# A change to a kernel

A Trainium2 kernel in raw Bass. Each change is traced through the code before it is run; then its result is given, and at the end why.

## The inputs

The reference program's inputs, by name, type and shape:

~~~text
x: float32 [6250, 64]
src: int32 [206250]
dst: int32 [206250]
edge_type_8: int32 [206250]
edge_weight: float32 [206250]
L0_gnn_conv_W: float32 [4, 64, 64]
L0_gnn_conv_b: float32 [4, 64]
L0_gnn_att_W: float32 [4, 1, 128]
L0_gnn_conv_nw: float32 [4, 64]
L0_gnn_conv_nb: float32 [4, 64]
L0_gnn_hid_W: float32 [4, 64, 64]
L0_gnn_hid_b: float32 [4, 64]
L0_gnn_hid_nw: float32 [4, 64]
L0_gnn_hid_nb: float32 [4, 64]
L1_gnn_head_w: float32 [64]
L1_gnn_head_b: float32 [1]
L1_gnn_tail_w: float32 [64]
L1_gnn_tail_b: float32 [1]
L1_gnn_rel_w: float32 [8]
L2_gnn_W1_root: float32 [64, 64]
L2_gnn_W1_rel: float32 [64, 64]
L2_gnn_b1: float32 [64]
L2_gnn_W2_root: float32 [64, 64]
L2_gnn_W2_rel: float32 [64, 64]
L2_gnn_b2: float32 [64]
~~~

## The kernel

This version passes the check below. Parts that the changes do not touch are left out, as marked.

~~~python
from contextlib import ExitStack
import concourse.bass as bass
from concourse import mybir
F32 = mybir.dt.float32
BF16 = mybir.dt.bfloat16
U8 = mybir.dt.uint8
FP8 = mybir.dt.float8e4
I32 = mybir.dt.int32
U16 = mybir.dt.uint16
ALU = mybir.AluOpType
ACT = mybir.ActivationFunctionType
AX = mybir.AxisListType.X
P = 128
N = 6250
F = 64
E = 206250
NB = -(-N // P)
NP = NB * P
LAST = N - (NB - 1) * P
TT = -(-E // P)
TF = 1620
EP = P * TF
LAYERS = 4
# ... lines 24 to 28 left out
NBK = CH // PB
TC = 108
LO = 112
H1 = 7
H2 = 8
HI = H1 * H2
BELOW = -2.0 ** 126
MID = 40
WIN = P
KC = 64
NCHUNK = TT * P // KC
NREC = EP // KC
KCOL = -(-NREC // P)
NRB = 74
NDB = NRB // 2
UC = 8
GU = KC // UC
HC = 2 * UC
HS = P // HC
PART = 4
EVERY = PART // 4
MIXED = (NB - 1) // PART * EVERY + 1
NWT = -(-NDB // 4)
NOROW = 100.0
# ... lines 53 to 58 left out
CAP = 1.0e38
SATURATED = 6.0e37
LEAST = 1.0e-37
# ... lines 62 to 65 left out
PARTS = [(0, 14), (14, 28), (28, 40), (40, NB)]
# ... lines 67 to 71 left out
def gnn(nc, x_in, src, dst, etype, eweight, conv_W, conv_b, att_W, conv_nw, conv_nb, hid_W, hid_b, hid_nw, hid_nb,
        head_w, head_b, tail_w, tail_b, rel_w, W1_root, W1_rel, b1, W2_root, W2_rel, b2, out):
    with ExitStack() as ctx:
        def sb(name, shape, dt=F32):
            return ctx.enter_context(nc.sbuf_tensor(name, shape, dt))
        def sem(name):
            return ctx.enter_context(nc.semaphore(name))
        def dram(name, shape, dt=F32):
            return nc.dram_tensor(name, shape, dt, kind="Internal").ap()
        src_pad = dram("src_pad", (EP,), I32)
        dst_pad = dram("dst_pad", (EP,), I32)
        ety_pad = dram("ety_pad", (EP,), I32)
        ew_pad = dram("ew_pad", (EP,))
        digit_rows = dram("digit_rows", (3, TF, P), U8)
# ... lines 86 to 91 stand in the diff
        lo_d = dram("lo_d", (EP,), U8)
        hi_d = dram("hi_d", (EP,), U8)
        d16_d = dram("d16_d", (EP,), U16)
        rec_d = dram("rec_d", (NREC, 4 * KC), U8)
        adj_d = dram("adj_d", (NRB, P, NB * P), U8)
        cw_d = dram("cw_d", (2, NDB, P, 5 * P), BF16)
        pads = [(src_pad, src), (dst_pad, dst), (ety_pad, etype), (ew_pad, eweight)]
        space = sb("space", [P, 41276])
        X = sb("X", [P, NB, F])
        V = sb("V", [P, NB, F])
        arena = space[:, 0:19360]
        flats = space[:, 19360:22600].rearrange("p (a t) -> p a t", a=2)
        cont = space[:, 22600:24220]
        reset = space[:, 24220:25840]
        U = space[:, 25840:34988]
        xT = space[:, 34988:41276]
        ident = sb("ident", [P, P])
# ... lines 109 to 113 left out
        ends = sb("ends", [P, NB], I32)
# ... lines 115 to 122 left out
        gath = sb("gath", [P, NB])
        small = sb("small", [P, 6, NB])
        lastc = sb("lastc", [P, 1])
        row_a = sb("row_a", [1, P])
        row_b = sb("row_b", [1, P + 1])
        rowc = sb("rowc", [1, 4, P])
# ... lines 129 to 150 left out
        half_rec = sb("half_rec", [P, NRB], I32)
# ... lines 152 to 156 left out
        VF = V[:, :, :].rearrange("p j f -> p (j f)")
        SQ = flats[:, :, :].rearrange("p a t -> p (a t)")[:, 0:NB * F].rearrange("p (j f) -> p j f", f=F)
        peF, zF = flats[:, 0, :], flats[:, 1, :]
        junk = VF[:, 1400:1400 + TF]
        relF = reset[:, :]
        def view(at, n, dt=F32):
            v = arena[:, at:at + n]
            return v if dt == F32 else v.bitcast(dt)
        at = 0
# ... lines 166 to 168 left out
        at = 4 * TF
# ... lines 170 to 179 left out
        assert at + TT + OR * CH * P // 4 <= 19360 and at + 3 * (TF // TC) * P <= 19360
        recs = view(3456, NRB * KC)
        lo_row = view(8192, NRB * KC // 2, BF16)
# ... lines 183 to 189 stand in the diff
        ohlo = space[:, at:at + HC * P].bitcast(BF16).rearrange("p (r s a e) -> p r s a e", r=2, a=P, e=2); at += HC * P
        ohhi = space[:, at:at + HC * NB].bitcast(BF16).rearrange("p (r s a e) -> p r s a e", r=2, a=NB, e=2); at += HC * NB
# ... lines 192 to 205 stand in the diff
        adj8 = view(at, 2 * NB * P // 4, U8).rearrange("p (h x) -> p h x", h=2); at += 2 * NB * P // 4
        adjb = view(at, 2 * NB * P // 2, BF16).rearrange("p (h x) -> p h x", h=2); at += 2 * NB * P // 2
# ... lines 208 to 215 left out
        def share(at, n, dt=F32):
            v = U[:, at:at + n]
            return v if dt == F32 else v.bitcast(dt)
# ... lines 219 to 225 left out
        d16 = share(6780 + TF // 2, TF // 2, U16)
        keylo = share(6780, KCOL * P // 2, BF16).rearrange("p (k a) -> p k a", a=P)
        keyhi = share(1920, KCOL * NRB // 2, BF16).rearrange("p (k a) -> p k a", a=NRB)
        at = 1920 + KCOL * NRB // 2
# ... lines 230 to 235 stand in the diff
        onesc = share(at, NRB); at += NRB
        run = share(at, 4 * NRB).rearrange("p (s b) -> p s b", s=4); at += 4 * NRB
        assert at <= 3840
        rec8 = recs.bitcast(U8).rearrange("p (b e) -> p b e", e=4 * KC)
        rec_lo, rec_hi = rec8[:, :, 0:KC], rec8[:, :, KC:2 * KC]
        rec_dst = recs.bitcast(U16).rearrange("p (b e) -> p b e", e=2 * KC)[:, :, KC:2 * KC]
        psum = ctx.enter_context(nc.psum_tensor("psum", [P, 8, 512], F32))
        pb = [psum[:, i, :] for i in range(8)]
# ... lines 244 to 264 left out
        last_ready = sem("last_ready"); row_psum = sem("row_psum"); crow_ready = sem("crow_ready")
        col_psum = sem("col_psum")
        logit_ready = sem("logit_ready"); exp_ready = sem("exp_ready")
        scan_ready = sem("scan_ready"); scan_stored = sem("scan_stored"); ends_gathered = [sem(f"ends_gathered{g}") for g in range(len(PARTS))]
# ... lines 269 to 274 left out
        at_psum = sem("at_psum"); at_read = sem("at_read")
        enc_ready = sem("enc_ready"); enc_stored = sem("enc_stored"); rec_stored = sem("rec_stored")
        keyz = sem("keyz"); key_loaded = sem("key_loaded"); key_onehot = sem("key_onehot"); key_psum = sem("key_psum")
        key_present = sem("key_present"); run_psum = sem("run_psum"); slot_ready = sem("slot_ready"); slot_psum = sem("slot_psum")
# ... lines 279 to 286 stand in the diff
        spot_ready = sem("spot_ready"); spotted = sem("spotted"); summed = sem("summed"); half_summed = sem("half_summed")
        adj_stored = [sem("adj_stored0"), sem("adj_stored1")]
# ... lines 289 to 300 left out
        def _(sp):
            sp.wait_ge(padz, 2)
            for k, (pad, full) in enumerate(pads):
# ... lines 304 to 308 left out
                elif k == 3:
                    sp.dma_start(pad[E:EP].rearrange("(a b) -> a b", a=10), fill.bitcast(F32)).then_inc(padded, 16)
                else:
                    sp.dma_start(pad[E:EP].rearrange("(a b) -> a b", a=10), fill).then_inc(padded, 16)
# ... lines 313 to 396 left out
            def scan_out(n, tile):
                sp.wait_ge(scan_ready, n + 1)
                sp.dma_start(scans_d.rearrange("(p t) a -> p (t a)", t=TF), tile).then_inc(scan_stored, 16)
            for k in range(LAYERS):
# ... lines 401 to 405 left out
                if k == 0:
                    sp.wait_ge(slot_ready, 1)
                    with nc.allow_non_contiguous_dma(reason="columns of halves of blocks"):
                        for table, halves in ((slot_rec, half_rec), (slot_dst, half_dst)):
                            for b in range(2):
                                for w in range(2):
                                    sp.dma_start(halves[KC * b:KC * b + KC, w:NRB:2], table[KC * w:KC * w + KC, b:NRB:2]).then_inc(half_moved, 16)
                if k == 1:
                    sp.wait_ge(code_read, CODES)
                    for n in range(2):
                        for which, tile in ((0, loT), (1, hiT)):
                            sp.dma_start(cw_d[n, :, :, which * P:(which + 1) * P].rearrange("d p x -> p d x"),
                                         tile.rearrange("p (d x) -> p d x", x=P)).then_inc(codes_stored, 16)
                if k == 2:
                    sp.wait_ge(w_kept, 1)
                    sp.dma_start(cw_d[1, :, :, 2 * P:5 * P].rearrange("d p x -> p d x"),
                                 w_keep.rearrange("p (d t) k c -> p d (t k c)", d=NDB)).then_inc(w_stored, 16)
                    sp.wait_ge(w_stored, 16)
                    sp.dma_start(etyI, ety_pad.rearrange("(p t) -> p t", t=TF)).then_inc(ety_loaded, 16)
# ... lines 425 to 430 left out
            sp.dma_start(xin[0:LAST, NB - 1, :], tail).then_inc(x_back, 16)
            sp.wait_ge(x_ready, 2 * LAYERS + 2)
# ... lines 433 to 457 stand in the diff
                        sp.wait_ge(adj_made, i * (4 * GU) + (2 * h + b + 1) * GU)
                        sp.sem_inc(sp_ok, 1)
                        at = slice(4 * i + 2 * h + b, 4 * i + 2 * h + b + 1) if isinstance(i, int) else bass.ds(i * 4 + (2 * h + b), 1)
                        sp.dma_start(adj_d[at].rearrange("b p x -> (b p) x"), adj[:, b, :, :].rearrange("p a s -> p (a s)")).then_inc(adj_stored[b], 16)
                if more:
# ... lines 463 to 469 stand in the diff
                        pair(n, i, h)
                pair(n, NDB // 2 - 1, 0)
# ... lines 472 to 478 stand in the diff
                    if n == 0:
# ... lines 480 to 485 left out
                with sp.Fori(1, NRB // 2) as i:
                    for h in range(2):
# ... lines 488 to 490 left out
                        sp.dma_start(adj8[:, h, :], adj_d[bass.ds(i * 2 + h, 1)].rearrange("b p x -> (b p) x")).then_inc(adj_loaded[h], 16)
# ... lines 492 to 497 left out
            sp.dma_start(V[:, :, :], x_d.rearrange("(j p) f -> p j f", p=P)).then_inc(x_back, 16)
# ... lines 499 to 506 left out
        def _(pool):
# ... lines 508 to 527 left out
            def scatter_heads(n):
# ... lines 529 to 531 left out
                for j in range(HI):
                    nc.gpsimd.indirect_dma_start(out=heads_d, out_offset=bass.IndirectOffsetOnAxis(ap=heads_at[0:LO, j:j + 1], axis=0),
                                                 in_=spread[0:LO, j:j + 1], in_offset=None).then_inc(heads_done, 16)
            def gather_ends(n, stored):
                pool.wait_ge(scan_stored, 16 * stored)
                for g, (lo, hi) in enumerate(PARTS):
                    for j in range(lo, hi):
                        nc.gpsimd.indirect_dma_start(out=gath[:, j:j + 1], out_offset=None, in_=scans_d,
                                                     in_offset=bass.IndirectOffsetOnAxis(ap=ends[:, j:j + 1], axis=0)).then_inc(ends_gathered[g], 16)
            def gather_chunks(out, table, each, lo=0, hi=NRB):
                for b in range(lo, hi):
                    nc.gpsimd.indirect_dma_start(out=out[:, b * each:(b + 1) * each], out_offset=None, in_=table,
                                                 in_offset=bass.IndirectOffsetOnAxis(ap=half_rec[:, b:b + 1], axis=0)).then_inc(
                                                     rec_rows if table is rec_d else weight_rows[b // 8], 16)
# ... lines 546 to 549 left out
            for k in range(LAYERS):
# ... lines 551 to 559 left out
                    records(0, NRB // 2)
# ... lines 561 to 569 stand in the diff
            nc.gpsimd.memset(xT[F:F + 1, :], 1.0).then_inc(ones_back, 1)
        @block.scalar
        def _(act):
            act.wait_ge(memz, 3)
            for c in range(TF // TC):
                act.wait_ge(low_psum, c + 1)
                nc.scalar.copy(srcR[:, c * P:(c + 1) * P], tb[c % 2][0:TC, 0:P]).then_inc(low_copied, 1)
            for g in range(4):
                act.wait_ge(bb_psum, g + 1)
                nc.scalar.copy(base_bc[:, g * (TT // 4):(g + 1) * (TT // 4)], pb[g][:, 0:TT // 4]).then_inc(bb_copied, 1)
            turned = [0]
            def copy_xt(lo, hi):
                for j in range(lo, hi, 4):
# ... lines 583 to 585 left out
                    nc.scalar.copy(xT[0:F, j * P:j * P + n], tb[(turned[0] - 1) % 2][0:F, 0:n]).then_inc(xt_copied, 1)
# ... lines 587 to 589 left out
            for j in range(NB):
                if j >= 1:
                    act.wait_ge(counted, j)
                nc.scalar.activation(signs, base_bc, ACT.Sign, bias=gath[:, j:j + 1], scale=-1.0,
                                     accum_out=small[:, 0, j:j + 1]).then_inc(counted, 1)
            act.wait_ge(rp_copied, 1)
            nc.scalar.dma_start(rowptr_d[0:NP].rearrange("(j p) -> j p", p=P), rowbox[0:NB, 0, :]).then_inc(rp_stored, 16)
# ... lines 597 to 642 left out
            nc.scalar.activation(peF, peF, ACT.Exp).then_inc(exp_ready, 1)
            def pair(n, i, h, unit=True, mix=True, put=True):
                D = i * 2 + (n * NDB + h)
                fixed = isinstance(i, int)
                for k in range(2 * GU):
                    b, c = k // GU, (k % GU) * UC
                    if unit:
                        u = i * (4 * GU) + (n * NDB * 2 * GU + h * 2 * GU + k + 1)
                        if n == 0:
                            if k % GU == 0 and not (fixed and i == 0 and h == 0):
                                act.wait_ge(adj_stored[b], i * 32 + 16 * h)
                            act.wait_ge(adj_psum, u)
                            nc.scalar.copy(adj[:, b, :, :].rearrange("p a (w s) -> p w a s", w=2)[:, :, :, c:c + UC],
                                           psum[:, 0:2, 0:UC * NB].rearrange("p w (s a) -> p w a s", a=NB)).then_inc(adj_made, 1)
                        act.wait_ge(wgt_psum, u)
                        if k == 0 and (n or not fixed or 2 * i + h > 1):
                            act.wait_ge(mixed, D - 1)
                        nc.scalar.copy(A[:, h, :, b * P:(b + 1) * P].rearrange("p a (w s) -> p w a s", w=2)[:, :, :, c:c + UC],
# ... lines 661 to 669 stand in the diff
                            act.wait_ge(slot_rows, D - 1)
                        act.wait_ge(mixed, D)
                        nc.scalar.copy(rowT[:, 1 - h, :], pb[6][:, 0:2 * P]).then_inc(rowt_ready, 1)
            def weighted_sum(n):
                pair(n, 0, 0, mix=False, put=False)
                pair(n, 0, 1, put=False)
                with act.Fori(1, NDB // 2) as i:
                    for h in range(2):
                        pair(n, i, h)
# ... lines 679 to 687 stand in the diff
                if before >= 2 or n:
                    act.wait_ge(applied, q * 4 + (n * NRB + r - 1))
                if load:
                    act.wait_ge(adj_loaded[r % 2], q * 32 + 16 * (n * (NRB // 2) + r // 2 + 1))
                    nc.scalar.copy(adjb[:, r % 2, 0:HALF], adj8[:, r % 2, 0:HALF]).then_inc(cast_act, 1)
# ... lines 693 to 709 left out
        def _(pe):
            pe.wait_ge(identz, 2)
            pe.wait_ge(loaded, 16 * NLOAD)
            for l in range(LAYERS):
                mm = nc.tensor.matmul(pb[4][0:F + 1, 2 * l:2 * l + 2], convw[:, l, :], attw[:, l, :], start=True, stop=True)
            for l in range(LAYERS):
                mm = nc.tensor.transpose(pb[5][0:F + 1, l * F:(l + 1) * F], hidw[:, l, :], ident[0:F, 0:F])
            for l in range(2):
                mm = nc.tensor.transpose(pb[5][0:F + 1, (LAYERS + l) * F:(LAYERS + l + 1) * F], rootw[:, l, :], ident[0:F, 0:F])
# ... lines 719 to 847 left out
            def products(n, weights, more):
                for g in range(NMG):
                    if g >= 6:
                        pe.wait_ge(mm_read, n * NMG + g - 5)
                    for j in range(8 * g, min(8 * g + 8, NB)):
                        o = pb[g % 6][:, (j - 8 * g) * F:(j - 8 * g + 1) * F]
                        nc.tensor.matmul(o, xT[0:F + 1, j * P:(j + 1) * P], weights, start=True, stop=False)
                        mm = nc.tensor.matmul(o, acc[0:F, j * P:(j + 1) * P], more, start=False, stop=True)
                    mm.then_inc(mm_psum, 1)
            def slots():
                pe.wait_ge(key_onehot, 1)
                for k in range(KCOL):
                    mm = nc.tensor.matmul(pb[5][:, 0:NRB], keylo[:, k, :], keyhi[:, k, :], start=(k == 0), stop=(k == KCOL - 1))
                mm.then_inc(key_psum, 1)
# ... lines 862 to 866 left out
            def codes():
                pe.wait_ge(lo_rows, 1)
                pe.wait_ge(hi_rows, 1)
                for g in range(CODES):
                    if g >= 4:
                        pe.wait_ge(code_read, g - 3)
                    row = lo_row if g % 2 == 0 else hi_row
                    for q in range(8 * (g // 2), min(8 * (g // 2) + 8, NDB)):
# ... lines 875 to 892 stand in the diff
            scalars(0)
            for k in range(LAYERS):
# ... lines 895 to 902 left out
                    slots()
# ... lines 904 to 917 stand in the diff
                early = k if isinstance(i, int) and n + i + h == 0 else 2
                ring = (k // 2) % 2
                if n == 0:
# ... lines 921 to 924 left out
                    for c in range(UC):
                        col = (k % 2) * UC + c
                        for w in range(2):
                            lo, hi = KC * w, KC * w + KC
                            mm = nc.tensor.matmul(psum[:, w, c * NB:(c + 1) * NB], ohlo[lo:hi, ring, col // 2, :, col % 2],
                                                  ohhi[lo:hi, ring, col // 2, :, col % 2], start=True, stop=True)
                    mm.then_inc(adj_psum, 1)
# ... lines 932 to 935 left out
                for c in range(UC):
                    col = (k % 2) * UC + c
                    for r in range(3):
                        for w in range(2):
                            lo, hi = KC * w, KC * w + KC
                            mm = nc.tensor.matmul(psum[:, 2 + 2 * (k % 2) + w, c * NB:(c + 1) * NB], ohlo[lo:hi, ring, col // 2, :, col % 2],
                                                  ohw[lo:hi, ring, r, col // 2, :, col % 2], start=(r == 0), stop=(r == 2))
# ... lines 943 to 963 stand in the diff
                        done = (k + 1) // EVERY * PART
                        for a in range(done - PART, min(done, NB)) if (k + 1) % EVERY == 0 else range(done, NB) if k == MIXED - 1 else ():
                            half = F * (a % 2)
                            mm = nc.tensor.matmul(pb[6][half:half + F, 0:2 * P], X[:, a, :], A[:, 1 - h, a, :], start=(a < 2), stop=(a >= NB - 2))
                        if k == MIXED - 1:
                            mm.then_inc(mixed, 1)
                    if mix and k == MIXED + 1:
                        pe.wait_ge(rowt_ready, D)
                        if put:
                            pe.wait_ge(summed, D - 1)
# ... lines 974 to 980 stand in the diff
                    for h in range(2):
                        pair(n, i, h)
                pair(n, NDB // 2, 0)
                pair(n, NDB // 2, 1, unit=False)
                pair(n, NDB // 2 + 1, 0, unit=False, mix=False)
            def block_step(n, q, r, before, load=True):
                if load:
# ... lines 988 to 991 left out
                    for a in range(NB):
                        mm = nc.tensor.matmul(pb[r % 2][:, 0:3 * F].rearrange("p (k f) -> p k f", k=3), adjb[:, r % 2, a * P:(a + 1) * P],
                                              pieces[:, :, a * F:(a + 1) * F], start=(a == 0), stop=(a == NB - 1))
                    mm.then_inc(applied, 1)
# ... lines 996 to 1002 left out
            def blocks(n):
# ... lines 1004 to 1009 left out
                for r in range(3):
# ... lines 1011 to 1023 stand in the diff
            for n in range(2):
                transpose_x(2 * LAYERS + 1 + n)
                blocks(n)
# ... lines 1027 to 1034 left out
        def _(dve):
            count = [0]
            def link(ins):
                count[0] += 1
                ins.then_inc(link_done, 1)
                dve.wait_ge(link_done, count[0])
# ... lines 1041 to 1048 left out
            nc.vector.tensor_scalar(ident[:, :], iota_row[:, 0:P], iota_col[:, 0:1], None, ALU.is_equal).then_inc(identz, 2)
# ... lines 1050 to 1174 left out
            def bc(v, lo, hi):
                return v[:, lo:hi].unsqueeze(2).to_broadcast([P, hi - lo, F])
# ... lines 1177 to 1193 left out
            def rmsnorm(l, which, lo, hi):
# ... lines 1195 to 1200 left out
                ins = nc.vector.tensor_tensor(X[:, lo:hi, :], v, b, ALU.add)
                ins.then_inc(x_ready if hi == NB else part_ready, 1)
            def layernorm():
                link(nc.vector.tensor_reduce(small[:, 4, :], V[:, :, :], AX, ALU.add))
                link(nc.vector.tensor_scalar(small[:, 4, :], small[:, 4, :], 1.0 / F, None, ALU.mult))
                link(nc.vector.tensor_tensor(V[:, :, :], V[:, :, :], bc(small[:, 4, :], 0, NB), ALU.subtract))
                ask()
                scale_rows(0, NB)
# ... lines 1209 to 1217 stand in the diff
                link(nc.vector.memset(row_b[:, P:P + 1] if back else row_b[:, 0:1], first))
                nc.vector.tensor_tensor_scan(way(row_b[:, 1 - back:P + 1 - back], back), way(row, back), way(row_a[:, :], back), first, op0,
                                             op1).then_inc(crow_ready, 1)
            def scan_on(n, tile, data, factors, op0, op1, back=0):
# ... lines 1222 to 1229 stand in the diff
                table_of(k)
                base = k * NCH
# ... lines 1232 to 1244 left out
                    two_picks(i)
                dve.wait_ge(pick_read, base + NCH)
# ... lines 1247 to 1286 stand in the diff
            def slots():
                dve.wait_ge(key_loaded, 32)
# ... lines 1289 to 1329 left out
            for k in range(LAYERS):
# ... lines 1331 to 1337 left out
                nc.vector.tensor_scalar(peF, peF, TOP, None, ALU.min).then_inc(logit_ready, 1)
                dve.wait_ge(exp_ready, k + 1)
                link(nc.vector.scalar_tensor_tensor(peF, peF, TINY, peF, ALU.is_ge, ALU.mult))
                scan(2 * k + 1, zF, peF, reset[:, :], rowc[:, 1, :], ALU.min, ALU.add, 0.0).then_inc(scan_ready, 1)
                if k == 0:
                    slots()
                if k == 1:
                    dve.wait_ge(rec_rows, 16 * NRB)
                    dve.wait_ge(half_moved, 128)
                    hi3 = hi_row.rearrange("p (b e) -> p b e", e=KC)
# ... lines 1348 to 1354 stand in the diff
                def convolved(g):
                    lo, hi = PARTS[g]
# ... lines 1357 to 1366 left out
                def hidden(g):
# ... lines 1368 to 1371 left out
                    nc.vector.scalar_tensor_tensor(V[:, lo:hi, :], p, 0.0, X[:, lo:hi, :], ALU.max, ALU.add).then_inc(part_read, 1)
# ... lines 1373 to 1395 left out
            link(scan(2 * LAYERS + 2, reset[:, :], peF, reset[:, :], rowc[:, 3, :], ALU.add, ALU.max, -CAP, back=1))
            link(nc.vector.tensor_tensor(zF, zF, reset[:, :], ALU.max))
            link(nc.vector.tensor_tensor(peF, peF, zF, ALU.subtract))
# ... lines 1399 to 1405 stand in the diff
            def onehots_of_step(n, i, h, t):
                done = i * (2 * HS) + (n * NDB * HS + h * HS + t)
# ... lines 1408 to 1412 left out
                if t == 0:
                    dve.wait_ge(cw_loaded[h], i * 16 + 16 * (n * (NDB // 2 + 1 - h) + 1))
                if not (isinstance(i, int) and n + i + h == 0 and t < 2):
                    dve.wait_ge(wgt_psum, i * (4 * GU) + 2 * (n * NDB * HS + h * HS + t - 1))
# ... lines 1417 to 1436 stand in the diff
                            else:
                                ins.then_inc(summed, 1)
                    if mix and t == 5:
                        for b in range(2):
                            block = bass.ds(i * 4 + (2 * h - 2 + b), 1) if not isinstance(i, int) else slice(4 * i + 2 * h - 2 + b, 4 * i + 2 * h - 1 + b)
                            ins = nc.vector.tensor_scalar(spot[:, 1 - h, b, :], iota_row[:, :], slot_rel[:, block], None, ALU.is_equal)
                        ins.then_inc(spot_ready, 1)
            def bases_of(i, count=4):
                return nc.values_load_multi_w_load_instructions(slot_base[0:1, bass.ds(i * 4 - 4, count)], engines=[mybir.EngineType.DVE],
# ... lines 1446 to 1451 stand in the diff
                    bases = bases_of(i)
# ... lines 1453 to 1474 stand in the diff
                if scale:
                    link(nc.vector.tensor_tensor(V[:, :, :], V[:, :, :], X[:, :, :], ALU.add))
            from_acc(0, True)
            layernorm()
            def block_step(n, q, r, before, load=True, row=True):
# ... lines 1480 to 1484 left out
                if row and before >= 2:
                    if before >= 4:
                        dve.wait_ge(placed, q * 4 + (n * NRB + r - 3))
                    nc.vector.tensor_reduce(rowsum[:, r % 2, :], thirds[r % 2], AX, ALU.add).then_inc(row_ready, 1)
# ... lines 1489 to 1493 left out
                if before >= 3:
                    o = (r - 3) % 4
                    first = nc.vector.value_load(slot_base[0:1, bass.ds(q * 4 + (r - 3), 1)], min_val=0, max_val=N - 1)
                    dve.wait_ge(placed, q * 4 + (n * NRB + r - 2))
                    win = acc[0:F, bass.ds(first, WIN)]
                    nc.vector.tensor_tensor(win, pb[2 + o][0:F, 0:P], win, ALU.add).then_inc(merged, 1)
                    dve.wait_ge(merged, q * 4 + (n * NRB + r - 2))
            def blocks(n):
# ... lines 1502 to 1557 left out
~~~

## The check

Each version is built for the chip and then run in the instruction-level simulator with its race detector on. The run must end, and the outputs must be finite and agree with the reference within bounds. A version can fail by a data race, a semaphore race, a deadlock, NaN or inf, wrong values, a read of memory that it has not written, or a refusal by the build. The simulator fills memory that was never written with NaN and refuses most reads of bytes that still belong to an earlier tile.

## Change 1, to the kernel above

~~~diff
--- before.py
+++ after.py
@@ -86,6 +86,7 @@
         onehots = dram("onehots", (NCH, P, CH * P), U8)
         heads_d = dram("heads_d", (EP, 1))
         scans_d = dram("scans_d", (EP, 1))
+        sums_d = dram("sums_d", (EP, 1))
         rowptr_d = dram("rowptr_d", (LO * HI + 16,))
         x_d = dram("x_d", (NP, F))
         rel_d = dram("rel_d", (P, TF))
@@ -183,7 +184,7 @@
         hi_row = view(10560, NRB * KC // 2, BF16)
         wrow = view(12928, NRB * KC)
         w_keep = view(3456, 3 * NRB * KC // 2, BF16).rearrange("p (t k c) -> p t k c", k=3, c=HC)
-        acc = arena[0:F + 1, 0:NP + WIN]
+        acc = arena[0:F, 0:NP + WIN]
         at = NP + WIN
         A = space[:, at:at + 4 * NB * P].rearrange("p (h a s) -> p h a s", h=2, s=2 * P); at += 4 * NB * P
         cw = space[:, at:at + 5 * P].bitcast(BF16).rearrange("p (h x) -> p h x", h=2); at += 5 * P
@@ -192,14 +193,12 @@
         ohw = space[:, at:at + 3 * HC * NB].bitcast(BF16).rearrange("p (r k s a e) -> p r k s a e", r=2, k=3, a=NB, e=2); at += 3 * HC * NB
         adj = space[:, at:at + NP // 2].bitcast(U8).rearrange("p (h a s) -> p h a s", h=2, s=P); at += NP // 2
         assert at <= 41276
-        w_cols = space[:, 23148:30252].bitcast(BF16).rearrange("p (t k c) -> p t k c", k=3, c=HC)
         loT = space[:, 30252:32620].bitcast(BF16)
         hiT = space[:, 32620:34988].bitcast(BF16)
         rowT = VF[:, 0:4 * P].rearrange("p (h x) -> p h x", h=2)
-        slots2 = VF[:, 4 * P:4 * P + 4 * (F + 1)].rearrange("p (h b x) -> p h b x", h=2, b=2)
+        slots2 = VF[:, 4 * P:4 * P + 4 * F].rearrange("p (h b x) -> p h b x", h=2, b=2)
         spot = VF[:, 8 * P + 4:12 * P + 4].rearrange("p (h b x) -> p h b x", h=2, b=2)
-        denom_half = VF[:, 2800:2800 + NRB]
-        denom = VF[:, 2874:2874 + NRB]
+        w_pair = VF[:, 2800:2800 + 2 * P].rearrange("p (h x) -> p h x", h=2)
         digits = VF[:, 1540:1540 + P].bitcast(BF16).rearrange("p (a e) -> p a e", e=2)
         w_left = VF[:, 1700:1700 + 1024].rearrange("p (h x) -> p h x", h=2)
         at = NP + WIN
@@ -230,6 +229,7 @@
         keyf = share(at, KCOL); at += KCOL
         keyi = share(at, 2 * KCOL, I32).rearrange("p (s k) -> p s k", s=2); at += 2 * KCOL
         keyb = share(at, KCOL, BF16).rearrange("p (s k) -> p s k", s=2); at += KCOL
+        sum_scan = share(3840, TF)
         upto = share(at, P // 2, BF16); at += P // 2
         every = share(at, P // 2, BF16); at += P // 2
         present = share(at, NRB // 2, BF16); at += NRB // 2
@@ -279,8 +279,8 @@
         rec_rows = sem("rec_rows"); lo_rows = sem("lo_rows"); hi_rows = sem("hi_rows")
         code_psum = sem("code_psum"); code_read = sem("code_read")
         half_moved = sem("half_moved"); weight_rows = [sem(f"weight_rows{q}") for q in range(NWT)]; wt_psum = sem("wt_psum"); wt_split = sem("wt_split")
-        wt_masked = sem("wt_masked"); denom_ready = sem("denom_ready"); denom_moved = sem("denom_moved"); denom_put = sem("denom_put")
-        w_kept = sem("w_kept"); codes_stored = sem("codes_stored"); w_stored = sem("w_stored"); w_split = sem("w_split"); w_first = sem("w_first"); w_rest = sem("w_rest"); cw_loaded = [sem("cw_loaded0"), sem("cw_loaded1")]
+        pair_rows = [sem("pair_rows0"), sem("pair_rows1")]; pair_psum = sem("pair_psum"); pair_step = sem("pair_step"); sums_stored = sem("sums_stored"); sums_gathered = sem("sums_gathered")
+        w_kept = sem("w_kept"); codes_stored = sem("codes_stored"); w_stored = sem("w_stored"); cw_loaded = [sem("cw_loaded0"), sem("cw_loaded1")]
         hi_made = sem("hi_made"); codes_ready = sem("codes_ready"); hot_ready = sem("hot_ready")
         adj_psum = sem("adj_psum"); adj_made = sem("adj_made"); wgt_psum = sem("wgt_psum"); wgt_made = sem("wgt_made")
         mixed = sem("mixed"); rowt_ready = sem("rowt_ready"); slot_rows = sem("slot_rows"); slots_copied = sem("slots_copied")
@@ -433,25 +433,11 @@
             sp.wait_ge(tile_saved, 16)
             sp.dma_start(relF, rel_d).then_inc(x_back, 16)
             pick_loads(LAYERS)
-            scan_out(LAYERS, peF)
-            sp.wait_ge(denom_ready, 1)
-            with nc.allow_non_contiguous_dma(reason="columns of halves of blocks"):
-                for b in range(2):
-                    for w in range(2):
-                        sp.dma_start(denom[KC * w:KC * w + KC, b:NRB:2], denom_half[KC * b:KC * b + KC, w:NRB:2]).then_inc(denom_moved, 16)
-            for q in range(NWT):
-                sp.wait_ge(w_split, q + 1)
-                lo, hi = 4 * q, min(4 * q + 4, NDB)
-                sp.dma_start(cw_d[0, lo:hi, :, 2 * P:5 * P].rearrange("d p x -> p d x"),
-                             w_cols[:, lo * HS:hi * HS, :, :].rearrange("p (d t) k c -> p d (t k c)", t=HS)).then_inc(w_rest if q else w_first, 16)
+            codes_of = [2 * P, 5 * P]
             def codes_in(n):
-                if n == 0:
-                    sp.wait_ge(codes_stored, 64)
-                    sp.wait_ge(w_first, 16)
-                else:
-                    sp.wait_ge(w_stored, 16)
+                sp.wait_ge(w_stored if n else codes_stored, 16 if n else 64)
                 for h in range(2):
-                    sp.dma_start(cw[:, h, :], cw_d[n, h]).then_inc(cw_loaded[h], 16)
+                    sp.dma_start(cw[:, h, 0:codes_of[n]], cw_d[n, h, :, 0:codes_of[n]]).then_inc(cw_loaded[h], 16)
             def pair(n, i, h, more=True):
                 if n == 0:
                     for b in range(2):
@@ -463,7 +449,7 @@
                     sp.wait_ge(hot_ready, i * (2 * HS) + (n * NDB * HS + (h + 1) * HS))
                     sp.sem_inc(sp_ok, 1)
                     at = slice(2 * i + h + 2, 2 * i + h + 3) if isinstance(i, int) else bass.ds(i * 2 + (h + 2), 1)
-                    sp.dma_start(cw[:, h, :], cw_d[n, at].rearrange("d p x -> (d p) x")).then_inc(cw_loaded[h], 16)
+                    sp.dma_start(cw[:, h, 0:codes_of[n]], cw_d[n, at, :, 0:codes_of[n]].rearrange("d p x -> (d p) x")).then_inc(cw_loaded[h], 16)
             def pairs(n):
                 with sp.Fori(0, NDB // 2 - 1) as i:
                     for h in range(2):
@@ -472,7 +458,9 @@
                 pair(n, NDB // 2 - 1, 1, more=False)
                 pair(n, NDB // 2, 0, more=False)
             codes_in(0)
-            sp.wait_ge(w_rest, 16 * (NWT - 1))
+            scan_out(LAYERS, peF)
+            sp.wait_ge(scan_ready, LAYERS + 2)
+            sp.dma_start(sums_d.rearrange("(p t) a -> p (t a)", t=TF), zF).then_inc(sums_stored, 16)
             pairs(0)
             def apply_loads(n):
                 for h in range(2):
@@ -561,9 +549,19 @@
                 if k == 1:
                     weights_of_edges(0, NRB // 2)
             scatter_heads(LAYERS)
-            pool.wait_ge(wt_psum, NWT)
             pool.wait_ge(scan_stored, 16 * (LAYERS + 1))
-            gather_chunks(wrow, scans_d.rearrange("(c e) a -> c (e a)", e=KC), KC)
+            for d in range(NDB):
+                if d >= 2:
+                    pool.wait_ge(pair_psum, d - 1)
+                for b in range(2):
+                    nc.gpsimd.indirect_dma_start(out=w_pair[:, d % 2, b * KC:(b + 1) * KC], out_offset=None,
+                                                 in_=scans_d.rearrange("(c e) a -> c (e a)", e=KC),
+                                                 in_offset=bass.IndirectOffsetOnAxis(ap=half_rec[:, 2 * d + b:2 * d + b + 1], axis=0)).then_inc(pair_rows[d % 2], 16)
+                if d == 1:
+                    pool.wait_ge(sums_stored, 16)
+                for j in range(7 * (d - 1), 7 * d) if 1 <= d <= NB // 7 else ():
+                    nc.gpsimd.indirect_dma_start(out=gath[:, j:j + 1], out_offset=None, in_=sums_d,
+                                                 in_offset=bass.IndirectOffsetOnAxis(ap=ends[:, j:j + 1], axis=0)).then_inc(sums_gathered, 16)
             for h in range(2):
                 pool.wait_ge(adj_stored[h], 16 * NDB)
             pool.wait_ge(summed, NDB)
@@ -661,9 +659,6 @@
                                        psum[:, 2 + 2 * (k % 2):4 + 2 * (k % 2), 0:UC * NB].rearrange("p w (s a) -> p w a s", a=NB)).then_inc(wgt_made, 1)
                     if put and k == 0:
                         act.wait_ge(slot_rows, D - 1)
-                        if n == 0:
-                            two = slice(4 * i + 2 * h - 4, 4 * i + 2 * h - 2) if fixed else bass.ds(i * 4 + (2 * h - 4), 2)
-                            nc.scalar.copy(slots2[:, h, :, F], denom[:, two]).then_inc(denom_put, 1)
                         nc.scalar.copy(slots2[:, h, :, 0:F], pb[7][:, 0:P].rearrange("p (b x) -> p b x", b=2)).then_inc(slots_copied, 1)
                     if mix and k == MIXED:
                         if n or not fixed or 2 * i + h > 1:
@@ -679,9 +674,8 @@
                 pair(n, NDB // 2, 0)
                 pair(n, NDB // 2, 1, unit=False)
                 pair(n, NDB // 2 + 1, 0, unit=False, mix=False)
-            act.wait_ge(w_first, 16)
-            act.wait_ge(w_rest, 16 * (NWT - 1))
-            act.wait_ge(denom_moved, 64)
+            act.wait_ge(scan_stored, 16 * (LAYERS + 1))
+            act.wait_ge(sums_stored, 16)
             weighted_sum(0)
             root_all()
             def block_step(n, q, r, before, load=True):
@@ -875,18 +869,15 @@
                         mm = nc.tensor.transpose(pb[g % 4].bitcast(BF16)[:, (q % 8) * P:(q % 8 + 1) * P], row[:, q * P:(q + 1) * P], ident_bf[:, :])
                     mm.then_inc(code_psum, 1)
                 pe.wait_ge(code_read, CODES)
-            def weights(n):
+            def weights():
                 for q in range(NWT):
-                    if n:
-                        pe.wait_ge(wt_masked, q + 1)
-                    else:
-                        pe.wait_ge(weight_rows[q], 16 * (min(8 * q + 8, NRB) - 8 * q))
+                    pe.wait_ge(weight_rows[q], 16 * (min(8 * q + 8, NRB) - 8 * q))
                     if q >= 4:
-                        pe.wait_ge(wt_split, n * NWT + q - 3)
+                        pe.wait_ge(wt_split, q - 3)
                     for j in range(4 * q, min(4 * q + 4, NDB)):
                         mm = nc.tensor.transpose(pb[q % 4][:, (j - 4 * q) * P:(j - 4 * q + 1) * P], wrow[:, j * P:(j + 1) * P], ident[:, :])
                     mm.then_inc(wt_psum, 1)
-                pe.wait_ge(wt_split, (n + 1) * NWT)
+                pe.wait_ge(wt_split, NWT)
             pe.wait_ge(bb_copied, 4)
             transpose_x(0)
             pe.wait_ge(xt_init, 2)
@@ -904,14 +895,13 @@
                 if k == 1:
                     codes()
                 if k == 2:
-                    weights(0)
+                    weights()
                 tail_of_layer(k)
             transpose_x(2 * LAYERS)
             scalars(LAYERS)
             pick(LAYERS)
-            for n in range(1, 3):
+            for n in range(1, 4):
                 carries(2 * LAYERS + n, back=int(n == 2))
-            weights(1)
             def products_of_unit(n, i, h, k):
                 u = i * (4 * GU) + (n * NDB * 2 * GU + h * 2 * GU + k + 1)
                 hot = i * (2 * HS) + (n * NDB * HS + h * HS + k // 2 + 1)
@@ -943,21 +933,20 @@
                 mm.then_inc(wgt_psum, 1)
             def pair(n, i, h, unit=True, mix=True, put=True):
                 D = i * 2 + (n * NDB + h)
-                M = F + 1 if n == 0 else F
                 for k in range(2 * GU):
                     if unit:
                         products_of_unit(n, i, h, k)
                     if put and k == 2:
-                        if n == 0:
-                            pe.wait_ge(denom_put, D - 1)
                         pe.wait_ge(slots_copied, D - 1)
                         pe.wait_ge(spot_ready, D - 1)
                         for b in range(2):
                             there = pb[7][:, (2 + b) * P:(3 + b) * P]
-                            mm = nc.tensor.matmul(there[0:M, :], slots2[:, h, b, 0:M], spot[:, h, b, :], start=True, stop=True)
+                            mm = nc.tensor.matmul(there[0:F, :], slots2[:, h, b, :], spot[:, h, b, :], start=True, stop=True)
                         mm.then_inc(spotted, 1)
                     if mix and k < MIXED:
                         if k == 0:
+                            if n == 0 and 2 <= D + 1 < NDB:
+                                pe.wait_ge(pair_step, 5 * (D + 1) + 1)
                             pe.wait_ge(wgt_made, i * (4 * GU) + (n * NDB * 2 * GU + h * 2 * GU))
                             if n or not isinstance(i, int) or 2 * i + h > 1:
                                 pe.wait_ge(rowt_ready, D - 1)
@@ -974,7 +963,15 @@
                         for b in range(2):
                             mm = nc.tensor.matmul(pb[7][:, b * F:(b + 1) * F], rowT[:, 1 - h, b * P:(b + 1) * P], fold[:, :], start=True, stop=True)
                         mm.then_inc(slot_rows, 1)
+                    if n == 0 and k == MIXED + 1 and D + 2 < NDB:
+                        turn_weights(D + 2)
+            def turn_weights(d):
+                pe.wait_ge(pair_rows[d % 2], 32 * (d // 2 + 1))
+                nc.tensor.transpose(pb[6][:, (2 + d % 2) * P:(3 + d % 2) * P], w_pair[:, d % 2, :], ident[:, :]).then_inc(pair_psum, 1)
             def weighted_sum(n):
+                if n == 0:
+                    turn_weights(0)
+                    turn_weights(1)
                 pair(n, 0, 0, mix=False, put=False)
                 pair(n, 0, 1, put=False)
                 for i in range(1, NDB // 2):
@@ -1011,13 +1008,12 @@
                     block_step(n, NRB // 4, r, 5, load=r < 2)
             def acc_rows(n):
                 pe.wait_ge(summed, (n + 1) * NDB)
-                M = F + 1 if n == 0 else F
                 for g in range(NB // 7):
                     if g >= 6:
                         pe.wait_ge(at_read, n * (NB // 7) + g - 5)
                     for j in range(7):
-                        mm = nc.tensor.transpose(pb[g % 6][:, j * M:(j + 1) * M], acc[0:M, (7 * g + j) * P:(7 * g + j + 1) * P],
-                                                 ident[0:M, 0:M])
+                        mm = nc.tensor.transpose(pb[g % 6][:, j * F:(j + 1) * F], acc[0:F, (7 * g + j) * P:(7 * g + j + 1) * P],
+                                                 ident[0:F, 0:F])
                     mm.then_inc(at_psum, 1)
             weighted_sum(0)
             acc_rows(0)
@@ -1209,9 +1205,9 @@
                 nc.vector.tensor_tensor(X[:, :, :], V[:, :, :], bc(small[:, 3, :], 0, NB), ALU.mult).then_inc(x_ready, 1)
             def way(a, back):
                 return a[:, ::-1] if back else a
-            def scan_rows(data, factors, op0, op1, first, back=0):
-                link(nc.vector.tensor_tensor_scan(junk, way(factors, back), way(data, back), first, op0, op1))
-                nc.vector.tensor_copy(lastc[:, :], junk[:, TF - 1:TF]).then_inc(last_ready, 1)
+            def scan_rows(data, factors, op0, op1, first, back=0, local=junk):
+                link(nc.vector.tensor_tensor_scan(local, way(factors, back), way(data, back), first, op0, op1))
+                nc.vector.tensor_copy(lastc[:, :], local[:, TF - 1:TF]).then_inc(last_ready, 1)
             def scan_carries(n, row, op0, op1, first, back=0):
                 dve.wait_ge(row_psum, n + 3)
                 link(nc.vector.tensor_copy(row_a[:, :], tb[0][0:1, 0:P]))
@@ -1222,8 +1218,8 @@
                 dve.wait_ge(col_psum, n + 1)
                 link(nc.vector.tensor_copy(carry[:, :], tb[1][:, 0:1]))
                 return nc.vector.tensor_tensor_scan(way(tile, back), way(factors, back), way(data, back), carry[:, 0:1], op0, op1)
-            def scan(n, tile, data, factors, row, op0, op1, first, back=0):
-                scan_rows(data, factors, op0, op1, first, back)
+            def scan(n, tile, data, factors, row, op0, op1, first, back=0, local=junk):
+                scan_rows(data, factors, op0, op1, first, back, local)
                 scan_carries(n, row, op0, op1, first, back)
                 return scan_on(n, tile, data, factors, op0, op1, back)
             def pick(k):
@@ -1247,40 +1243,21 @@
             def spread_heads(n, event):
                 dve.wait_ge(heads_loaded, 16 * (event + 2))
                 link(scan(n, zF, zF, cont[:, :], rowc[:, 0, :], ALU.mult, ALU.add, 0.0))
-            def weights(n):
-                def columns_of(q):
-                    return slice(4 * q * P, min(4 * q + 4, NDB) * P)
-                def mask(q):
-                    cols = columns_of(q)
-                    dve.wait_ge(weight_rows[q], 32 * (min(8 * q + 8, NRB) - 8 * q))
-                    nc.vector.scalar_tensor_tensor(wrow[:, cols], hi_row[:, cols], NOROW / 2, wrow[:, cols], ALU.is_lt, ALU.mult).then_inc(wt_masked, 1)
-                    dve.wait_ge(wt_masked, q + 1)
-                    each = wrow[:, cols].rearrange("p (c e) -> p c e", e=KC)
-                    ins = nc.vector.tensor_reduce(denom_half[:, 8 * q:min(8 * q + 8, NRB)], each, AX, ALU.add)
-                    if q == NWT - 1:
-                        ins.then_inc(denom_ready, 1)
-                out = w_cols if n else w_keep
-                if n:
-                    mask(0)
+            def weights():
                 for q in range(NWT):
-                    cols = columns_of(q)
+                    cols = slice(4 * q * P, min(4 * q + 4, NDB) * P)
                     wide = cols.stop - cols.start
                     rest_of = w_left[:, q % 2, 0:wide]
-                    if n and q + 1 < NWT:
-                        mask(q + 1)
-                    dve.wait_ge(wt_psum, n * NWT + q + 1)
+                    dve.wait_ge(wt_psum, q + 1)
                     nc.vector.tensor_copy(rest_of, pb[q % 4][:, 0:wide]).then_inc(wt_split, 1)
-                    dve.wait_ge(wt_split, n * NWT + q + 1)
-                    parts = [out[:, cols.start // HC:cols.stop // HC, r, :] for r in range(3)]
+                    dve.wait_ge(wt_split, q + 1)
+                    parts = [w_keep[:, cols.start // HC:cols.stop // HC, r, :] for r in range(3)]
                     rest_of = rest_of.rearrange("p (t c) -> p t c", c=HC)
                     link(nc.vector.tensor_copy(parts[0], rest_of))
                     link(nc.vector.tensor_tensor(rest_of, rest_of, parts[0], ALU.subtract))
                     link(nc.vector.tensor_copy(parts[1], rest_of))
                     ins = nc.vector.tensor_tensor(parts[2], rest_of, parts[1], ALU.subtract)
-                    if n:
-                        ins.then_inc(w_split, 1)
-                        dve.wait_ge(w_split, q + 1)
-                    elif q == NWT - 1:
+                    if q == NWT - 1:
                         ins.then_inc(w_kept, 1)
                     else:
                         link(ins)
@@ -1348,7 +1325,7 @@
                     link(nc.vector.tensor_tensor(hi3, rec_dst, half_dst[:, :].unsqueeze(2).to_broadcast([P, NRB, KC]), ALU.not_equal))
                     nc.vector.scalar_tensor_tensor(hi3, hi3, NOROW, rec_hi, ALU.mult, ALU.add).then_inc(hi_rows, 1)
                 if k == 2:
-                    weights(0)
+                    weights()
                 if k == 3:
                     nc.vector.memset(xin[:, NB - 1, :], 0.0).then_inc(xin_zero, 1)
                     relations()
@@ -1399,7 +1376,9 @@
             nc.vector.tensor_scalar(peF, peF, 0.0, None, ALU.min).then_inc(logit_ready, 1)
             dve.wait_ge(exp_ready, LAYERS + 1)
             nc.vector.memset(row_a[:, :], 0.0).then_inc(scan_ready, 1)
-            weights(1)
+            dve.wait_ge(scan_ready, LAYERS + 1)
+            link(nc.vector.tensor_scalar(reset[:, :], cont[:, :], CAP, None, ALU.mult))
+            scan(2 * LAYERS + 3, zF, peF, reset[:, :], rowc[:, 1, :], ALU.min, ALU.add, 0.0, local=sum_scan).then_inc(scan_ready, 1)
             def twice(n):
                 link(nc.vector.tensor_copy(digits, iota_bf[:, :].unsqueeze(2).to_broadcast([P, P, 2])))
                 link(nc.vector.memset(acc, 0.0))
@@ -1417,20 +1396,38 @@
                 nc.vector.tensor_tensor(ohhi[:, ring, :, :, :], pairs_of(cw[:, h, P + t * HC:P + (t + 1) * HC], NB), table(NB), ALU.is_equal).then_inc(hi_made, 1)
                 nc.vector.tensor_tensor(ohlo[:, ring, :, :, :], pairs_of(cw[:, h, t * HC:(t + 1) * HC], P), table(P), ALU.is_equal).then_inc(codes_ready, 1)
                 dve.wait_ge(hi_made, done + 1)
+                if n == 0 and t == 0:
+                    dve.wait_ge(pair_step, i * 10 + 5 * (h + 1))
                 three = cw[:, h, 2 * P + t * 3 * HC:2 * P + (t + 1) * 3 * HC].rearrange("p (k s e) -> p k s e", k=3, e=2).unsqueeze(3).to_broadcast([P, 3, UC, NB, 2])
                 each = ohhi[:, ring, :, :, :].unsqueeze(1).to_broadcast([P, 3, UC, NB, 2])
                 nc.vector.tensor_tensor(ohw[:, ring, :, :, :, :], each, three, ALU.mult).then_inc(hot_ready, 1)
-            def pair(n, i, h, bases, unit=True, mix=True, put=True):
+            def weights_of_pair(i, h, at):
+                first = i * 10 + at
+                dve.wait_ge(pair_psum, i * 2 + (at // 5 + 1))
+                rest_of = w_left[:, h, 0:P]
+                nc.vector.tensor_copy(rest_of, pb[6][:, (2 + h) * P:(3 + h) * P]).then_inc(pair_step, 1)
+                dve.wait_ge(pair_step, first + 1)
+                rest_of = rest_of.rearrange("p (t c) -> p t c", c=HC)
+                parts = [cw[:, h, 2 * P:5 * P].rearrange("p (t k c) -> p t k c", k=3, c=HC)[:, :, r, :] for r in range(3)]
+                nc.vector.tensor_copy(parts[0], rest_of).then_inc(pair_step, 1)
+                dve.wait_ge(pair_step, first + 2)
+                nc.vector.tensor_tensor(rest_of, rest_of, parts[0], ALU.subtract).then_inc(pair_step, 1)
+                dve.wait_ge(pair_step, first + 3)
+                nc.vector.tensor_copy(parts[1], rest_of).then_inc(pair_step, 1)
+                dve.wait_ge(pair_step, first + 4)
+                nc.vector.tensor_tensor(parts[2], rest_of, parts[1], ALU.subtract).then_inc(pair_step, 1)
+            def pair(n, i, h, bases, unit=True, mix=True, put=True, more=True):
                 D = i * 2 + (n * NDB + h)
                 for t in range(HS):
                     if unit:
                         onehots_of_step(n, i, h, t)
+                    if n == 0 and more and t == 0 and mix:
+                        weights_of_pair(i, 1 - h, 5 * h + 5)
                     if put and t == 2:
                         dve.wait_ge(spotted, D - 1)
-                        M = F + 1 if n == 0 else F
                         for b in range(2):
-                            win = acc[0:M, bass.ds(bases[2 * h + b], P)]
-                            ins = nc.vector.tensor_tensor(win, pb[7][0:M, (2 + b) * P:(3 + b) * P], win, ALU.add)
+                            win = acc[0:F, bass.ds(bases[2 * h + b], P)]
+                            ins = nc.vector.tensor_tensor(win, pb[7][0:F, (2 + b) * P:(3 + b) * P], win, ALU.add)
                             if b == 0:
                                 ins.then_inc(half_summed, 1)
                                 dve.wait_ge(half_summed, D - 1)
@@ -1446,6 +1443,9 @@
                                                                 min_val=0, max_val=N - 1)[1]
             def weighted_sum(n):
                 twice(n)
+                if n == 0:
+                    for h in range(2):
+                        weights_of_pair(0, h, 5 * h)
                 pair(n, 0, 0, None, mix=False, put=False)
                 pair(n, 0, 1, None, put=False)
                 with dve.Fori(1, NDB // 2) as i:
@@ -1453,22 +1453,23 @@
                     for h in range(2):
                         pair(n, i, h, bases)
                 bases = bases_of(NDB // 2)
-                pair(n, NDB // 2, 0, bases)
-                pair(n, NDB // 2, 1, bases, unit=False)
+                pair(n, NDB // 2, 0, bases, more=False)
+                pair(n, NDB // 2, 1, bases, unit=False, more=False)
                 bases = bases_of(NDB // 2 + 1, 2)
                 pair(n, NDB // 2 + 1, 0, bases, unit=False, mix=False)
                 dve.wait_ge(summed, (n + 1) * NDB)
             weighted_sum(0)
             def from_acc(n, scale):
-                M = F + 1 if scale else F
+                if scale:
+                    dve.wait_ge(sums_gathered, 16 * NB)
+                    link(nc.vector.tensor_scalar(small[:, 5, :], gath[:, :], LEAST, None, ALU.max))
+                    link(nc.vector.reciprocal(small[:, 5, :], small[:, 5, :]))
                 for g in range(NB // 7):
                     lo, hi = 7 * g, 7 * g + 7
                     dve.wait_ge(at_psum, n * (NB // 7) + g + 1)
-                    p = pb[g % 6][:, 0:7 * M].rearrange("p (j f) -> p j f", f=M)
+                    p = pb[g % 6][:, 0:7 * F].rearrange("p (j f) -> p j f", f=F)
                     if scale:
-                        link(nc.vector.tensor_scalar(small[:, 5, lo:hi], p[:, :, F], LEAST, None, ALU.max))
-                        link(nc.vector.reciprocal(small[:, 5, lo:hi], small[:, 5, lo:hi]))
-                        nc.vector.tensor_tensor(V[:, lo:hi, :], p[:, :, 0:F], bc(small[:, 5, :], lo, hi), ALU.mult).then_inc(at_read, 1)
+                        nc.vector.tensor_tensor(V[:, lo:hi, :], p, bc(small[:, 5, :], lo, hi), ALU.mult).then_inc(at_read, 1)
                     else:
                         nc.vector.tensor_tensor(V[:, lo:hi, :], p, X[:, lo:hi, :], ALU.add).then_inc(at_read, 1)
                 dve.wait_ge(at_read, (n + 1) * (NB // 7))
~~~

### Trace

1. Hunks in order.
- `sums_d` is a new DRAM tensor.
- `acc` drops to F partitions and `slots2` to F columns. `w_cols`, `denom` and `denom_half` go, and `w_pair = VF[:, 2800:3056]` comes.
- `sum_scan = share(3840, TF)` is a new view in `U`.
- Semaphores `pair_rows[0..1]`, `pair_psum`, `pair_step`, `sums_stored` and `sums_gathered` replace the denom and split ones.
- SP: `codes_in(0)` loads only 256 columns and waits on `codes_stored`. `scan_out` now follows it, then zF goes to `sums_d`.
- Pool: two chunk gathers per double block into `w_pair`, and 49 gathers into `gath`.
- ACT: the denom copy goes, and the waits become `scan_stored` and `sums_stored`.
- PE: `weights` runs once, there is a third carry, and `turn_weights(d)` writes `pb[6]` columns 256:512.
- DVE: scan 2*LAYERS+3 uses `local=sum_scan`. `weights_of_pair` splits weights into `cw`. `from_acc` divides by gathered sums.

2. Addresses. NB=49, NRB=74, NDB=37, TF=1620, HS=8, MIXED=13. `acc` is 0:6400, `A` 6400:31488, `cw` 31488:32128, `ohlo` 32128:34176, `ohhi` 34176:34960, `ohw` 34960:37312, `adj` 37312:40448. In VF, `spot` is 1028:1540, `digits` 1540:1668, `w_left` 1700:2724 and `w_pair` 2800:3056, of 3136 columns, so they are disjoint. `junk` (1400:3020) meets `w_pair`, which is why the new scan takes another local tile.

3. Is the dropped mask needed for the mixing weights? Unmatched edges get `NOROW` added to the high code, so `ohhi` is 0 for them and `ohw` is 0 times a finite weight. Only the denominator needed the mask, and it now comes from a segmented sum with `reset = cont*CAP` and `rowc[:, 1, :]`, the form the layers use. Values agree on the printed lines.

4. Semaphore counts for the scan. `scan_ready` reaches LAYERS+1 at the `row_a` memset and LAYERS+2 at the new scan. SP waits for exactly these. PE's `range(1, 4)` supplies carry 2*LAYERS+3, with `back` only for n=2. No cycle: SP needs DVE, DVE needs PE's carry, and PE's carries precede `turn_weights`.

5. Pool and PE slots. For d=0 and d=1 the gathers go out freely. For d=2 the pool waits `pair_psum` 1, so turn 0 has read slot 0. For d=36 it waits 35, so turn 34 is done. PE waits 32*(d//2+1): 32 for d=0 and d=1, 608 for d=36; two DMAs of 16 per d match. Gathers to `gath` cover 7*(d-1) to 7*d for d=1..7, which is 49, and `sums_gathered` reaches 16*49.

6. `pair_step` by hand. d=0 and d=1 take 0..10 before pair D=0. At D=1, `weights_of_pair(0, 0, 10)` waits `pair_psum` 3 (d=2). At D=2, at=5 gives first=15 and waits 4 (d=3). At D=35, first=180 and the wait is 37 (d=36). `onehots_of_step` waits 5*(D+1). PE issues turn D+2 at k=14 of pair D, so DVE at pair D+1 finds it. No deadlock: DVE makes the first one-hots before its weight wait, and these are what PE's k=0 product needs.

7. Does turning into `pb[6]` clear accumulation bits of a mixing group? The Trainium skill's PSUM page says a first write clears the whole bank over its quadrants. The group runs k=0..12 and turn D+2 comes at k=14, after `rowt_ready` D, so no group is open.

8. Bank 6 in steady state. Mixing of pair D writes columns 0:256 while slot D+1 sits at 256:512. `pe.wait_ge(pair_step, 5 * (D + 1) + 1)` orders DVE's read before the mixing write: 11 for D=1, 181 for D=35. Turn D+2 follows that wait and ACT's copy, and turn 2 at D=0 follows hot 8, after both initial splits. These are ordered.

9. Bank 6 at the start. PE issues `turn_weights(0)` then `turn_weights(1)`. DVE runs `weights_of_pair(0, 0, 0)`, which waits `pair_psum` 1 only (0*2 + 0//5 + 1), and copies `pb[6][:, 256:384]`. Does anything hold turn 1 until that copy ends, or the copy until turn 1 ends? Turn 1 waits only `pair_rows[1]` 32, and the pool issues those gathers without a DVE wait. The DVE copy would need `pair_psum` 2. So PE's write to columns 384:512 and DVE's read of 256:384 share bank 6 and all quadrants with no order. The PSUM page of the Trainium skill makes that a collision even at disjoint columns. The copy and the memset in `twice(0)` make overlap in time less likely, but they order nothing.

10. `sum_scan` is space 29680:31300. `loT` is 30252:32620 and SP's layer 1 DMA reads it, counting `codes_stored`. The only printed wait for 64 is in `codes_in(0)` on SP. DVE reaches the new scan after `exp_ready` and its own `scan_ready`, neither of which descends from that SP wait on printed lines. The old `w_cols` stopped at 30252, just short of `loT`. Whether a left-out line waits earlier is not visible; on the printed lines the new scan's write is unordered with that DMA read.

11. Other places. `cw` columns 0:256 (DMA) and 256:640 (DVE) are disjoint in pass 0. Pass 1 loads all 640 from `cw_d[1]`. ACT writes `A` over peF, zF and `sum_scan` only after `scan_stored` and `sums_stored`, which follow the scans. Transposes of `acc` use F by F identity and 7*64=448 columns of a bank. The removed `wt_psum` wait guarded `wrow`, which is no longer refilled.

12. Weighing. Counts, shapes and values hold. Two orderings are missing: the first DVE read of bank 6 against turn 1, visible in full, and `sum_scan` over `loT`, which depends on left-out lines. Both are races and would stop the run before any value check. The remaining chance of passing is that the detector judges bank sharing only by actual overlap and a hidden wait covers `loT`. A data race is the forecast.

Verdict before the run: it fails with a data race (chance of passing: 30 in 100).

### Result

The version failed with a data race.

~~~text
PsumBankConflict: PSUM bank conflict (core 0): DVE READ(psum) and the earlier PE WRITE(psum) both use PSUM bank 6, partitions 0-31, and nothing orders them: the earlier instruction is PE instruction #25419 and engine DVE is only synchronized with PE instructions through #25418.
Prior Instruction I-13050 :  PE Matmult wait:S[pair_rows1]>=32 out=[dt.float32@psum_set+3456:[[4096, 128], [1, 128]]] in=[dt.float32@ident_set:[[128, 128], [1, 128]], dt.float32@V_set+2928:[[3136, 128], [1, 128]]] start_tensor_calc=True stop_tensor_calc=True is_transpose=True tile_size=(128, 128) tile_position=(0, 0)  update:S[pair_psum]++1
Current Instruction I-90425 : DVE TensorCopy wait:S[pair_psum]>=1 out=[dt.float32@V_set+1700:[[3136, 128], [1, 128]]] in=[dt.float32@psum_set+3328:[[4096, 128], [1, 128]]]  update:S[pair_step]++1
~~~

## Trying a fix

Step 9 found this: PE I-13050 is `turn_weights(1)` (offset 3456 = bank 6, column 384), and DVE I-90425 reads column 256 after `pair_psum>=1`. The first call must count both opening turns. Raising only `at == 0` to 2 leaves every later wait unchanged.

~~~diff
--- before.py
+++ after.py
@@ -1404,5 +1404,5 @@
             def weights_of_pair(i, h, at):
                 first = i * 10 + at
-                dve.wait_ge(pair_psum, i * 2 + (at // 5 + 1))
+                dve.wait_ge(pair_psum, i * 2 + max(at // 5 + 1, 2))
                 rest_of = w_left[:, h, 0:P]
                 nc.vector.tensor_copy(rest_of, pb[6][:, (2 + h) * P:(3 + h) * P]).then_inc(pair_step, 1)
~~~

With 2 counted, both opening turns end before the first DVE read. The gathers for `d` 0 and 1 need no DVE progress on this wait, so no cycle appears. Later turns follow `pair_step` and `rowt_ready`. The run passed the `sum_scan` write of step 10 without a report, so a wait there is likely left out. The main risk is a later fault in the double-block loop or the division that this stop hid. Chance of passing: 77 in 100.

The patched version passed the check.

The passing run confirms that it is enough for the first copy to count both opening turns, and it is not a run on a chip. The patch cures the fault by adding one order: turn 1 ends before the first copy. "Later turns follow `pair_step` and `rowt_ready`" is false for turn 2: in the pair `D` = 0, with `mix=False`, PE takes neither wait. The order there comes from `hot_ready`: the count `hot` is computed on a printed line, and PE's wait for it is on left-out lines. The left-out wait for `sum_scan` stays a guess. The printed lines show no second place to mend.

## Why change 1 failed

The rule that decides is on the Trainium skill's PSUM page: two engines must be kept apart by bank and quadrant, disjoint columns included. Before the change `weights(1)` turned group `q` into `pb[q % 4]`, so DVE's wait for `q + 1` covered all that PE had yet put into that bank. The change puts both slots into one bank and kept a wait for the reader's own turn.

On a chip. The page reports `PSUM_COLLISION`, with mostly wrong data for the reader, if the two overlap in time. Whether this kernel's timing makes them overlap is not run.

The trace in hindsight. Step 9 decided it: it named the pair of instructions and the wait of 1.

Step 12's "Two orderings are missing" is false as a count of faults: one is. Step 10's doubt, `sum_scan` at 29680:31300 over `loT` at 30252:32620, rested on left-out lines; the overlap is real, but the patched version keeps it and its race detector reports nothing. What orders it is not printed.

Step 7's "after `rowt_ready` `D`" is false for turn 2, since the pair `D` = 0 has `mix=False` and skips that wait. Its conclusion holds there too, because that pair mixes nothing and no group is open.

The other numbers recount: the waits of 608, 35 and 37, `pair_step` 11 and 181, and the space sums. Step 12's hope that the detector judges bank sharing only by overlap in time is settled: it objects to missing order.

To carry over. When a PSUM bank holds two ping-pong slots, check the first trips: every write of another engine to that bank, in a quadrant that the reader touches, must be ordered before the read or after it, not only the write to the reader's own slot. The reader can wait for the write, or the writer can wait for the read.
